# A change to a kernel

A Trainium2 kernel in raw Bass. Each change is traced through the code before it is run; then its result is given, and at the end why.

## The inputs

The reference program's inputs, by name, type and shape:

~~~text
x: float32 [64, 32, 256]
ctx_1024: float32 [64, 257, 128]
mask_BxS2_bf1: bool [64, 257]
L0_xattn_Wq: float32 [256, 2048]
L0_xattn_Wk: float32 [128, 1024]
L0_xattn_Wv: float32 [128, 1024]
L0_xattn_Wo: float32 [2048, 256]
L0_attn_Wqkv_w: float32 [768, 256]
L0_attn_Wqkv_b: float32 [768]
L0_attn_out_w: float32 [256, 256]
L0_attn_out_b: float32 [256]
L0_ffn_router_w: float32 [64, 256]
L0_ffn_w_gate: float32 [64, 256, 96]
L0_ffn_w_up: float32 [64, 256, 96]
L0_ffn_w_down: float32 [64, 96, 256]
L1_xattn_Wq: float32 [256, 2048]
L1_xattn_Wk: float32 [128, 2048]
L1_xattn_Wv: float32 [128, 2048]
L1_xattn_Wo: float32 [2048, 256]
L1_xattn_gq: float32 [128]
L1_xattn_gk: float32 [128]
L1_attn_wq_codes: float32 [256, 2048]
L1_attn_wq_scales: float32 [8, 2048]
L1_attn_bq: float32 [2048]
L1_attn_wk_codes: float32 [256, 2048]
L1_attn_wk_scales: float32 [8, 2048]
L1_attn_bk: float32 [2048]
L1_attn_wv_codes: float32 [256, 2048]
L1_attn_wv_scales: float32 [8, 2048]
L1_attn_bv: float32 [2048]
L1_attn_wo_codes: float32 [2048, 256]
L1_attn_wo_scales: float32 [64, 256]
L1_attn_bo: float32 [256]
L1_ffn_gate_w: float32 [256, 8]
L1_ffn_fc1_w: float32 [8, 256, 256]
L1_ffn_fc1_b: float32 [8, 256]
L1_ffn_fc2_w: float32 [8, 256, 256]
L1_ffn_fc2_b: float32 [8, 256]
L1_ffn_alpha: float32 [8]
~~~

## The kernel

This version passes the check below. Parts that the changes do not touch are left out, as marked.

~~~python
from contextlib import ExitStack
import concourse.bass as bass
from concourse import mybir
ALU = mybir.AluOpType
ACT = mybir.ActivationFunctionType
F32 = mybir.dt.float32
U32 = mybir.dt.uint32
AX_X = mybir.AxisListType.X
P = 128
B, T, D = 64, 32, 256
S2, DC = 257, 128
H, HD = 16, 128
KVH = 8
AH, AD = 16, 16
E0, K0, F0, CAP = 64, 8, 96, 64
FP4_ROWS = 32
E1, F1 = 8, 256
TOP = 2
NC = D // P
NT = B * T // P
BT = P // T
KEYS = B * S2
LN_EPS = 1e-5
SCALE = float(HD) ** -0.5
SLOTS = E0 * CAP
FOLDED = NC * P + D
GROUP = 512
REST = KEYS % GROUP
RK_COPIES = 4
PAIR = S2 + (S2 - 1) // P * DC
NOWHERE = SLOTS
DENSE = 2
RT = NT - DENSE
ROOM = RT * P
TILES = TOP * RT + E1 - 1
EXPERT_ROWS = E1 * ROOM + (E1 - 1) * P
# ... lines 37 to 42 stand in the diff
    def __call__(self, ins, alone=False):
        self.n += 1
        ins.then_inc(self.sem, 1)
        self.eng.wait_ge(self.sem, self.base + self.n)
        if alone:
            apart(self.eng, self.passed)
def apart(eng, passed):
    eng.sem_inc(passed, 1)
class Scope:
    def __init__(self, nc, ctx, name):
        self.nc, self.ctx, self.name, self.sems = nc, ctx, name, []
    def sb(self, name, shape, dt=F32):
        return self.ctx.enter_context(self.nc.sbuf_tensor(f"{self.name}_{name}", shape, dt))
    def ps(self, name, shape=(P, 512), dt=F32):
        return self.ctx.enter_context(self.nc.psum_tensor(f"{self.name}_{name}_ps", list(shape), dt))
    def sem(self, name):
        handle = self.ctx.enter_context(self.nc.semaphore(f"{self.name}_{name}"))
        self.sems.append(handle)
        return handle
    def pool_dma_sem(self, name):
        self.sems.append(self.nc.alloc_semaphore(name=f"{self.name}_{name}"))
        return self.sems[-1]
    def block(self):
        with self.nc.Block() as block:
            @block.sync
            def _(sp):
                for handle in self.sems:
                    sp.sem_clear(handle)
        return self.ctx.enter_context(self.nc.Block())
def begin(nc, I, x_sb, ident, folded):
    with ExitStack() as ctx:
        sc = Scope(nc, ctx, "in")
# ... lines 75 to 85 left out
        def _(sp):
# ... lines 87 to 92 left out
            sp.dma_start(x_sb[:, 0:NT, :], I["x"].rearrange("(n b) t d -> (b t) n d", b=BT)).then_inc(x_loaded, 16)
# ... lines 94 to 145 left out
class KeyNorms:
# ... lines 147 to 149 left out
    def __init__(self, sc, ident, ctxT, wk, stats, sums, rk_dram, chunks, banks=NQ, spans=(), groups=()):
# ... lines 151 to 166 left out
    def rows(c):
# ... lines 168 to 170 left out
    def keys(self, pe, c):
        n = self.rows(c)
# ... lines 173 to 178 left out
    def turn(self, pe, j):
# ... lines 180 to 183 left out
        for c in range(a, b):
            n = self.rows(c)
            ins = pe.transpose(self.rk_ps[0:H, (c - a) * P:(c - a) * P + n], self.sums[0:n, c, :], self.ident[0:n, 0:n])
        ins.then_inc(self.rk_turned, 1)
    def square(self, act, c):
        n = self.rows(c)
# ... lines 190 to 196 left out
    def root(self, act, k, from_act=True):
        a, b = self.spans[k]
        n = self.rows(b - 1)
# ... lines 200 to 211 left out
    def stat(self, dve, c, q):
        n, m = self.rows(c), self.order[c] * self.NQ + q
# ... lines 214 to 221 left out
    def add_up(self, dve, k, first=None, from_dve=True):
        a, b = self.spans[k]
        first = self.first if first is None else first
        n = self.rows(b - 1)
# ... lines 226 to 233 left out
        to = self.sums[0:n, a:b, :].rearrange("p c (h q e) -> p c q e h", q=2, e=2)
# ... lines 235 to 238 left out
    def invert(self, dve, j, roots):
        a, b = self.groups[j]
        n = self.rows(b - 1)
# ... lines 242 to 263 left out
def cross_attention(nc, I, layer, x_sb, ident, ctxT, folded, spare, rk_dram, last_cols, pairs, slots_all=None,
                    weights_all=None, slot_out=None, after=None, head=None, slot_rows=None, held=None):
    with ExitStack() as ctx:
        sc = Scope(nc, ctx, f"xa{layer}")
        G = 2
        NB = G * BT
# ... lines 270 to 276 left out
        ROWS = 8
# ... lines 278 to 280 left out
        KB = S2 // P
# ... lines 282 to 286 left out
        assert S2 == KB * P + 1 and 2 * KB == R and R <= AHEAD <= 2 * R and SR % ROWS_AT_ONCE == 0
# ... lines 288 to 304 left out
        if layer == 0:
# ... lines 306 to 310 left out
            rows, last_rows = held[:, :].rearrange("p (n k d) -> p n k d", n=ROWS, k=KB), sc.sb("last_rows", [B, DC])
            cleared, next_loaded = sc.sem("cleared"), sc.sem("next_loaded")
        else:
            q_sum, q_rms = sc.sb("q_sum", [P, G, H]), sc.sb("q_rms", [P, G, H])
            row_scale = sc.sb("row_scale", [P, G, BT, R])
# ... lines 316 to 329 left out
        last_ready, rows_loaded, ones_set = sc.sem("last_ready"), sc.sem("rows_loaded"), sc.sem("ones_set")
# ... lines 331 to 343 left out
        scored, exped = sc.sem("scored"), sc.sem("exped")
# ... lines 345 to 351 left out
        def _(sp):
            if layer == 0:
                sp.dma_start(mask_rows[:, :], I["mask_BxS2_bf1"]).then_inc(rows_loaded, 16)
                sp.dma_start(last_rows[:, :], ctx_in[:, KB * P, :]).then_inc(last_loaded, 16)
                sp.dma_start(mask[:, 0:NB, :], I["mask_BxS2_bf1"][0:NB, :].partition_broadcast(P)).then_inc(pre_loaded, 16)
                for b in range(ROWS):
                    sp.dma_start(rows[:, b], ctx_in[b:b + 1, 0:KB * P, :].rearrange("a (k p) d -> p (a k) d", p=P)
# ... lines 359 to 361 left out
                def store(item, b):
                    sp.wait_ge(ctx_kept, item + 1)
                    to = pairs[bass.ds(item, 1), :, :].rearrange("a p n -> p (a n)")
                    sp.dma_start(to[:, 0:S2], ctxT[:, bass.ds(item * S2, S2)]).then_inc(columns_stored, 16)
# ... lines 366 to 370 left out
                assert SLOTS == ITERS * CLEARS * 2 * P
                def clear(n):
                    sp.dma_start(parts[bass.ds(n, 1), :, :].rearrange("a p d -> p (a d)"), zeros).then_inc(cleared, 16)
                with sp.Fori(0, ITERS - 1) as i:
                    for b in range(NB):
# ... lines 376 to 378 left out
                        sp.dma_start(rows[:, b], ctx_in[bass.ds(item + ROWS, 1), 0:KB * P, :].rearrange(
                            "a (k p) d -> p (a k) d", p=P)).then_inc(keys_loaded[b], 16)
                        sp.dma_start(last_key[:, b, :], ctx_in[bass.ds(item + ROWS, 1), KB * P, :].broadcast_to([P, DC])
# ... lines 382 to 398 left out
            def items(i, codes=False):
                for b in range(NB):
                    item = i * NB + b
                    sp.wait_ge(mixed, item + 1)
                    sp.dma_start(pair[:, b % RING, :], pairs[bass.ds(item, 1), :, :].rearrange("a p n -> p (a n)")
                                 ).then_inc(keys_loaded[b % RING], 16)
                    sp.wait_ge(weighed, item * R)
                    for j in range(HR):
                        src = rk_dram[bass.ds(item, 1), :, j * R:(j + 1) * R, :].rearrange("a c r s -> (a c) (r s)")
# ... lines 408 to 426 left out
        def _(pe):
# ... lines 428 to 443 left out
            def turn_ctx(i, b):
# ... lines 445 to 448 left out
                for k in range(KB):
                    ins = pe.transpose(misc_ps[1][:, (half * KB + k) * P:(half * KB + k + 1) * P], rows[:, at, k, :], ident[:, :])
# ... lines 451 to 463 left out
            def score(i, s):
# ... lines 465 to 471 left out
                pe.matmul(score_ps[s % 2][:, 0:S2], qT[:, b, r * HR:(r + 1) * HR, :].rearrange("p h t -> p (h t)"),
                          columns[:, b % RING, :] if layer else ctxT[:, bass.ds((i * NB + b) * S2, S2)], start=True, stop=True).then_inc(scored, 1)
# ... lines 474 to 492 left out
            def project(i, t, heads):
                if heads.start == 0:
                    pe.wait_ge(mix_kept, i * NB + (t + 1) * BT)
# ... lines 496 to 545 left out
            if layer == 0:
                pe.wait_ge(last_loaded, 16)
                pe.transpose(score_ps[0][:, 0:B], last_rows[:, :], ident[0:B, 0:B]).then_inc(last_turned, 1)
                for b in range(CTX_AHEAD):
                    pe.wait_ge(keys_loaded[b], 32)
                    for k in range(KB):
                        ins = pe.transpose(first_ps[b][:, k * P:(k + 1) * P], rows[:, b, k, :], ident[:, :])
# ... lines 553 to 567 left out
        def _(act):
# ... lines 569 to 585 left out
            def exp(i, s):
# ... lines 587 to 590 left out
                else:
                    act.wait_ge(shifted, i * (ST // ROWS_AT_ONCE) + s // ROWS_AT_ONCE + 1)
                    scale, least = row_scale[:, b // BT, b % BT, s % R:s % R + 1], shift[:, col]
# ... lines 594 to 603 left out
            def keep_mix(i, b):
# ... lines 605 to 608 left out
                item = bass.ds(i * NB + b, 1)
# ... lines 610 to 650 left out
        def _(dve):
# ... lines 652 to 654 left out
            def row_stats(g, link):
                for t in range(G):
                    ins = dve.bn_stats(stats[:, t, :], x_sb[:, bass.ds(g * G + t, 1), :])
# ... lines 658 to 661 left out
            def normalize(g):
                dve.wait_ge(rstd_ready, g + 1)
                dve.wait_ge(x_turned, g)
                for t in range(G):
                    dve.tensor_scalar(xn[:, t, :], x_sb[:, bass.ds(g * G + t, 1), :], mv[:, t, 0:1], rstd[:, t:t + 1],
# ... lines 667 to 675 left out
            def weigh(i, s):
# ... lines 677 to 689 left out
                dve.wait_ge(scored, i * ST + s + 1)
# ... lines 691 to 693 left out
            def shift_rows(i, first):
# ... lines 695 to 697 left out
                dve.scalar_tensor_tensor(out=shift[:, cols], in0=top[:, cols], scalar=-1.0,
                                         in1=row_scale[:, b // BT, b % BT, r:r + ROWS_AT_ONCE], op0=ALU.mult, op1=ALU.mult
# ... lines 700 to 712 left out
            def add(i, t):
                dve.wait_ge(projected, i * G + t + 1)
                tile = x_sb[:, bass.ds(i * G + t, 1), :].rearrange("p a d -> p (a d)")
                dve.tensor_tensor(tile, tile, misc_ps[t][:, 0:D], ALU.add).then_inc(added, 1)
            def take(j, n):
                t, k = n % G, n // G
                tile = x_sb[:, bass.ds((j + 1) * G + t, 1), :].rearrange("p a d -> p (a d)")
# ... lines 720 to 723 left out
                dve.scalar_tensor_tensor(out=tile, in0=got[:, t, k, :], scalar=weights_all[:, bass.ds(((j + 1) * G + t) * K0 + k, 1)],
# ... lines 725 to 729 left out
            def keep_ctx(i, b):
                dve.wait_ge(ctx_turned, i * NB + (b + 1))
                apart(dve, passed)
                dve.tensor_copy(ctxT[:, bass.ds((i * NB + b) * S2, KB * P)], misc_ps[1][:, b % 2 * KB * P:(b % 2 + 1) * KB * P]
                                ).then_inc(ctx_kept, 1)
            def iteration(i, last, more):
# ... lines 736 to 751 left out
                if not last:
# ... lines 753 to 757 left out
                    assert link.n == LINKS, link.n
# ... lines 759 to 771 left out
            if layer == 0:
                dve.wait_ge(rows_loaded, 16)
# ... lines 774 to 794 left out
            assert link.n == FIRST, link.n
# ... lines 796 to 801 left out
        def _(pool):
# ... lines 803 to 809 left out
            def mask_bias(i, b, link):
# ... lines 811 to 813 left out
                link(pool.tensor_copy(valid[:, :], mask[:, bass.ds(i * NB + b, 1), :].rearrange("p a s -> p (a s)")),
# ... lines 815 to 817 left out
            def less_last(i, b):
# ... lines 819 to 822 left out
                pool.tensor_tensor(keys[:, b % RING], rows[:, b % ROWS], last_key[:, b % ROWS, :].unsqueeze(1).broadcast_to([P, KB, DC]), ALU.subtract
                                   ).then_inc(keys_ready, 1)
            def row_scales(g, link):
# ... lines 826 to 831 left out
                for b in range(BT):
# ... lines 833 to 840 left out
            def iteration(i, last, more):
# ... lines 842 to 861 left out
                assert last or link.n == LINKS, link.n
            def next_places(g):
# ... lines 864 to 867 left out
                pool.tensor_copy(places[:, :, :], slots_all[:, bass.ds(g * G, G), :]).then_inc(placed, 1)
                pool.wait_ge(placed, g)
                apart(pool, pool_passed)
            def gather(rows):
                for n in rows:
                    t, k = n // K0, n % K0
                    pool.indirect_dma_start(out=got[:, t, k, :], out_offset=None, in_=slot_out,
                                            in_offset=bass.IndirectOffsetOnAxis(ap=places[:, t, k:k + 1], axis=0),
# ... lines 876 to 896 left out
            assert link.n == FIRST, link.n
# ... lines 898 to 917 left out
def self_attention(nc, I, x_sb, ident, folded, wk_next, router):
    with ExitStack() as ctx:
        sc = Scope(nc, ctx, "sa0")
# ... lines 921 to 942 left out
        v_made, v_kept, scored, based = sc.sem("v_made"), sc.sem("v_kept"), sc.sem("scored"), sc.sem("based")
# ... lines 944 to 949 left out
        assert TURNS % 2 == 0
        def behind(n):
            return not isinstance(n, int) or n >= 0
        def tile_of(n):
            return x_sb[:, bass.ds(n, 1), :].rearrange("p a d -> p (a d)")
# ... lines 955 to 971 left out
        def _(pe):
# ... lines 973 to 991 left out
            def score(n, odd):
# ... lines 993 to 996 left out
                for c in range(NC):
                    for b in range(BT):
                        q = slice(b * T, (b + 1) * T)
                        pe.matmul(score_ps[odd][q, c * HC:(c + 1) * HC, :], qkT[:, odd, c, q],
                                  k_heads[:, odd, c * HC:(c + 1) * HC, q], start=True, stop=True).then_inc(scored, 1)
            def mix(n, odd):
# ... lines 1003 to 1006 left out
                for h in range(AH):
                    cols = slice(h * AD, (h + 1) * AD)
                    for b in range(BT):
# ... lines 1010 to 1062 left out
        def _(act):
# ... lines 1064 to 1071 left out
            def keep_v(n, odd):
                if not isinstance(n, int) or n > 1:
                    act.wait_ge(mixed, BT * (n - 1))
# ... lines 1075 to 1112 left out
        def _(dve):
# ... lines 1114 to 1121 left out
            def shift(n, odd, link):
                dve.wait_ge(scored, NC * BT * (n + 1))
# ... lines 1124 to 1127 left out
            def flip(n, odd, link):
                if not isinstance(n, int) or n > 1:
                    dve.wait_ge(mixed, BT * (n - 1))
# ... lines 1131 to 1135 left out
            def divide(n, odd):
                dve.wait_ge(mix_turned, n)
                dve.wait_ge(mixed, BT * (n + 1))
# ... lines 1139 to 1152 left out
            assert link.n == FIRST, link.n
            def turn(n, odd):
# ... lines 1155 to 1162 left out
                assert link.n == LINKS, link.n
# ... lines 1164 to 1173 left out
        def _(pool):
# ... lines 1175 to 1193 left out
            def mask_keys(n, odd):
                for c in range(NC):
                    if not isinstance(n, int) or n > 1:
                        pool.wait_ge(scored, NC * BT * (n - 1))
# ... lines 1198 to 1215 left out
def route(nc, I, x_sb, ident, router, slots_all, weights_all, slot_rows, norms_of, w_in, w_out, next_loads):
    with ExitStack() as ctx:
        sc = Scope(nc, ctx, "rt")
# ... lines 1219 to 1223 left out
        prob, rest, chosen, before = (sc.sb(n, [P, E0]) for n in ("prob", "rest", "chosen", "before"))
# ... lines 1225 to 1391 left out
        def _(pool):
# ... lines 1393 to 1409 left out
            def scatter(n):
                pool.wait_ge(places_ready, n + 1)
                apart(pool, passed)
                for k in range(K0):
                    pool.indirect_dma_start(out=slot_rows, out_offset=bass.IndirectOffsetOnAxis(ap=places[:, n % 2, k:k + 1], axis=0),
# ... lines 1415 to 1443 left out
def experts(nc, I, ident, slot_rows, slot_out, norms_of, w_in, w_out, part_in):
    with ExitStack() as ctx:
        sc = Scope(nc, ctx, "ex")
        BUF = EXPERT_RING
        TURNS = E0 // 2
        PAIR = 2
        assert PAIR * CAP == P
        rows = sc.sb("rows", [P, BUF, D])
# ... lines 1452 to 1462 left out
        rows_loaded, loaded = [sc.sem(f"rows_loaded{n}") for n in range(BUF)], [sc.sem(f"loaded{n}") for n in range(BUF)]
# ... lines 1464 to 1473 left out
        assert chunks_of(SECOND).start >= ROOTED and chunks_of(TURNS - 1).stop == late.start
# ... lines 1475 to 1480 left out
        def _(sp):
            loads = expert_loads(sp, I, w_in, w_out)
            def load_rows(t):
                sp.dma_start(rows[:, t % BUF, :], slot_rows[t * P:(t + 1) * P, :]).then_inc(rows_loaded[t % BUF], 16)
# ... lines 1485 to 1491 left out
        def _(pe):
            def turn(t):
                pe.wait_ge(rows_loaded[t % BUF], t // BUF * 16 + 16)
# ... lines 1495 to 1498 left out
                for j in range(NC):
                    ins = pe.transpose(turn_ps[:, j * P:(j + 1) * P], rows[:, t % BUF, j:D:NC], ident[:, :])
# ... lines 1501 to 1626 left out
def first_rows(sc, xn=None):
# ... lines 1628 to 1630 left out
def bridge(nc, I, x_sb, ident, ctxT, slots_all, weights_all, slot_out, wk, wv, wo, gains, norms_of, folded, wq, head):
    with ExitStack() as ctx:
        sc = Scope(nc, ctx, "br")
# ... lines 1634 to 1656 left out
        assert EARLY + 3 == len(groups) and [c for h in CHUNKS for c in CHUNKS[h]] == list(range(BRIDGE, ALL_CHUNKS))
# ... lines 1658 to 1707 left out
        def _(dve):
# ... lines 1709 to 1752 left out
            assert FIRST_ADD + SPREAD < H
        @block.gpsimd
        def _(pool):
            for t in range(G + 1):
                to = got[:, t] if t < G else next_rows(ctxT)[:, 0]
                apart(pool, passed)
                for k in range(K0):
                    pool.indirect_dma_start(out=to[:, k, :], out_offset=None, in_=slot_out,
                                            in_offset=bass.IndirectOffsetOnAxis(ap=slots_all[:, t, k:k + 1], axis=0),
# ... lines 1762 to 1771 left out
        sc = Scope(nc, ctx, "moe")
# ... lines 1773 to 1796 left out
class fp4_weights:
    def __init__(self, I, big, spare):
        self.I = I
# ... lines 1800 to 1818 left out
    def load_scales(self, sp, m, loaded):
        PARTS = P // FP4_ROWS
        name, g = self.pieces[m]
        chunks, cols = self.place(name, g)
        rows = self.I[f"L1_attn_{name}_scales"].rearrange("(c b) n -> b c n", b=PARTS)
        for b in range(PARTS):
            sp.dma_start(self.scale_slot(m)[b * FP4_ROWS:(b + 1) * FP4_ROWS, :, :],
                         rows[b][chunks, cols].partition_broadcast(FP4_ROWS)).then_inc(loaded, 16)
def self_attention_fp4(nc, I, x_sb, ident, weights, ahead, w, q, expert_rows, expert_ids):
    with ExitStack() as ctx:
        sc = Scope(nc, ctx, "sa1")
# ... lines 1830 to 1850 left out
        scored, shifted, exped, probsT_ready = (sc.sem(n) for n in ("scored", "shifted", "exped", "probsT_ready"))
# ... lines 1852 to 1855 left out
        expert_base, block_start, tile_number = sc.sb("expert_base", [P, E1]), sc.sb("block_start", [P, RT]), sc.sb("tile_number", [P, TILES])
        prob, others, chosen, before, gate, code, picked = (sc.sb("r_" + n, [P, E1]) for n in (
            "prob", "others", "chosen", "before", "gate", "code", "picked"))
# ... lines 1859 to 1861 left out
        number, numbers, no_one = sc.sb("number", [P, TOP]), sc.sb("numbers", [P, TOP], U32), sc.sb("no_one", [P, EXPERT_ROWS // P], U32)
        held, started = sc.sb("held", [P, E1, RT]), sc.sb("started", [P, 4, 2 * E1])
        passed_by, owner, passed_tiles, start_tile = sc.sb("passed_by", [P, TILES, E1]), sc.sb("owner", [P, TILES]), sc.sb(
            "passed_tiles", [P, TILES]), sc.sb("start_tile", [P, TILES])
        r_var_ready, r_rstd_ready, r_normed, r_turned, r_xnT_ready, r_routed, r_shifted, r_exped = (sc.sem("r_" + n) for n in (
            "var_ready", "rstd_ready", "normed", "turned", "xnT_ready", "routed", "shifted", "exped"))
        r_chosen, r_counted, r_placed, totalled, listed = (sc.sem(n) for n in ("r_chosen", "r_counted", "r_placed", "totalled", "listed"))
        r_const_step, r_consts_ready, r_pool_chain, gate_loaded, rows_ahead = (sc.sem(n) for n in (
            "r_const_step", "r_consts_ready", "r_pool_chain", "gate_loaded", "rows_ahead"))
        scattered = sc.pool_dma_sem("scattered")
        no_one_set, ids_cleared = sc.sem("no_one_set"), sc.sem("ids_cleared")
        route_ps = sc.ps("route")
        logits, count_ps, total_ps = route_ps[:, 0:E1], route_ps[:, E1:2 * E1], route_ps[:, 2 * E1:3 * E1]
        block = sc.block()
        pieces = weights.pieces
        assert NG == SA_GROUPS
        @block.sync
        def _(sp):
            for g in range(NG):
                weights.load_codes(sp, "wo", g, codes_loaded)
            for m in range(SCALE_SLOTS, len(pieces)):
                sp.wait_ge(scaled, m - SCALE_SLOTS + 1)
                weights.load_scales(sp, m, scales_loaded[m % SCALE_SLOTS])
            for to, what in ahead[:2]:
                sp.dma_start(to, what).then_inc(gate_loaded, 16)
            sp.wait_ge(no_one_set, 1)
            sp.dma_start(expert_ids.rearrange("(p n) a -> p (n a)", p=P), no_one[:, :]).then_inc(ids_cleared, 16)
            with nc.allow_non_contiguous_dma(reason="one bias per partition"):
                for to, what in ahead[2:]:
                    sp.dma_start(to, what).then_inc(ahead_loaded, 16)
            sp.wait_ge(ahead_loaded, 16 * len(ahead[2:]))
# ... lines 1893 to 1903 stand in the diff
                pe.wait_ge(normed, n + 1)
                pe.wait_ge(xnT_ready, n)
                for c in range(NC):
                    ins = pe.transpose(turn_ps[:, c * P:(c + 1) * P], xn[:, c * P:(c + 1) * P], ident[:, :])
                ins.then_inc(x_turned, 1)
            def turn_routed(n):
                pe.wait_ge(r_normed, n + 1)
                for c in range(NC):
                    ins = pe.transpose(turn_ps[:, D + c * P:D + (c + 1) * P], r_xn[:, c * P:(c + 1) * P], ident[:, :])
                ins.then_inc(r_turned, 1)
            def choose_experts(n):
                pe.wait_ge(r_xnT_ready, n + 1)
                for c in range(NC):
                    ins = pe.matmul(logits, r_xnT[:, c, :], w["gate_w"][:, c, :], start=(c == 0), stop=(c == NC - 1))
                ins.then_inc(r_routed, 1)
            def count(n):
                pe.wait_ge(r_chosen, n + 1)
                pe.wait_ge(r_placed, n)
                pe.matmul(count_ps, upto[:, :], chosen[:, :], start=True, stop=False)
                pe.matmul(count_ps, ones[:, :], before[:, :], start=False, stop=True).then_inc(r_counted, 1)
            def project_qk(n, first, route=False):
                pe.wait_ge(xnT_ready, n + 1)
                for g in range(NG):
                    if route and g == NG - 1:
                        turn_routed(n - 2)
                    if first:
                        pe.wait_ge(scaled, 2 * g + 2)
                    for w, ps, kept, made in ((wq, work_ps[0], q_kept, q_made), (wk, work_ps[1], k_kept, k_made)):
                        if g:
# ... lines 1933 to 1957 left out
            def score(n):
# ... lines 1959 to 1961 left out
                for h in range(H):
                    for b in range(BT):
                        q = slice(b * T, (b + 1) * T)
                        ins = pe.matmul(score_ps[q, h, :], qT[:, h, q], kT[:, h, q], start=True, stop=True)
                        if h == H - 1:
                            ins.then_inc(scored, 1)
# ... lines 1968 to 2011 left out
        def _(act):
# ... lines 2013 to 2016 left out
            def keep_k(n, g):
                act.wait_ge(scored, BT * n)
# ... lines 2019 to 2065 left out
        def _(dve):
            PLAIN_LINKS, LINKS = 6, 16
            def tile_of(n):
                return x_sb[:, bass.ds(n, 1), :].rearrange("p a d -> p (a d)")
# ... lines 2070 to 2077 left out
            def keep_q(n, g):
                dve.wait_ge(scored, BT * n)
# ... lines 2080 to 2082 left out
            def shift(n, link):
                dve.wait_ge(scored, BT * n + BT)
# ... lines 2085 to 2092 left out
            def turn_probs(n):
                dve.wait_ge(mixed, NG * n)
                for b in range(BT):
# ... lines 2096 to 2130 left out
            def place(n, link):
# ... lines 2132 to 2139 left out
                for k in range(TOP):
                    ins = dve.scalar_tensor_tensor(out=picked[:, :], in0=code[:, :], scalar=codes[:, k:k + 1], in1=gate[:, :],
                                                   op0=ALU.is_equal, op1=ALU.mult, accum_out=q["gates"][:, bass.ds(n * TOP + k, 1)])
                    link(ins)
            def list_tiles(link):
                dve.wait_ge(totalled, 1)
                link(dve.tensor_tensor(held[:, :, :], total_ps.unsqueeze(2).broadcast_to([P, E1, RT]),
                                       block_start[:, :].unsqueeze(1).broadcast_to([P, E1, RT]), ALU.is_gt))
                link(dve.tensor_reduce(started[:, 0, E1:], held[:, :, :], AX_X, ALU.add))
                for m, d in enumerate((1, 2, 4)):
                    link(dve.tensor_tensor(started[:, m + 1, E1:], started[:, m, E1:], started[:, m, E1 - d:2 * E1 - d], ALU.add))
                link(dve.tensor_tensor(passed_by[:, :, :], tile_number[:, :].unsqueeze(2).broadcast_to([P, TILES, E1]),
                                       started[:, 3, E1:].unsqueeze(1).broadcast_to([P, TILES, E1]), ALU.is_ge))
                link(dve.tensor_reduce(owner[:, :], passed_by[:, :, :], AX_X, ALU.add))
                link(dve.tensor_tensor(passed_by[:, :, :], passed_by[:, :, :],
                                       started[:, 0, E1:].unsqueeze(1).broadcast_to([P, TILES, E1]), ALU.mult))
                link(dve.tensor_reduce(passed_tiles[:, :], passed_by[:, :, :], AX_X, ALU.add))
                link(dve.scalar_tensor_tensor(out=start_tile[:, :], in0=owner[:, :], scalar=float(RT), in1=passed_tiles[:, :],
                                              op0=ALU.mult, op1=ALU.subtract))
                link(dve.tensor_tensor(start_tile[:, :], start_tile[:, :], tile_number[:, :], ALU.add))
                link(dve.tensor_scalar(q["tiles"][:, 0, 0:TILES], owner[:, :], float(E1 - 1), None, ALU.min))
                dve.tensor_scalar(q["tiles"][:, 1, 0:TILES], start_tile[:, :], float(P), None, ALU.mult).then_inc(listed, 1)
            dve.memset(before[:, :], 0.0).then_inc(r_const_step, 1)
            dve.memset(pair[:, :], -2.0).then_inc(r_const_step, 1)
            dve.memset(q["tiles"][:, :, :], 0)
# ... lines 2165 to 2174 left out
            def iteration(i, route, base):
                link = Chain(dve, dve_chain, base, passed)
                keep_q(i + 1, 0)
                shift(i, link)
                if route:
                    stats_routed(i - 1, link)
                keep_q(i + 1, 1)
                divide(i, link)
                if route:
                    normalize_routed(i - 1)
                keep_q(i + 1, 2)
                turn_probs(i)
                keep_q(i + 1, 3)
                stats_of(i + 2, link)
                if route:
                    shift_routed(i - 1)
                for g in range(NG):
                    keep_mix(i, g)
                normalize(i + 2)
                if route:
                    choose(i - 1, link)
                    place(i - 1, link)
                add(i, link)
                assert link.n == (LINKS + PLAIN_LINKS if route else PLAIN_LINKS), link.n
            iteration(0, False, 2)
            dve.wait_ge(r_const_step, 3)
            dve.wait_ge(r_consts_ready, 1)
            dve.wait_ge(gate_loaded, 32)
            with dve.Fori(1, NT - 1) as i:
                iteration(i, True, (i - 1) * (PLAIN_LINKS + LINKS) + 2 + PLAIN_LINKS)
            link = Chain(dve, dve_chain, RT * (PLAIN_LINKS + LINKS) + 2 + PLAIN_LINKS, passed)
# ... lines 2206 to 2214 stand in the diff
            pool.memset(minus_half[:, :], -0.5).then_inc(half_set, 1)
            pool.wait_ge(half_set, 1)
            def scale_of(n):
                link = Chain(pool, pool_chain, n, passed)
                pool.wait_ge(var_ready, n + 1)
                apart(pool, passed)
                rstd_of(pool, mv, rstd, minus_half, link).then_inc(rstd_ready, 1)
            scale_of(0)
            scale_of(1)
            for m, (name, g) in enumerate(pieces):
                to = weights.piece(name, g)
                if m >= SCALE_SLOTS:
                    pool.wait_ge(scales_loaded[m % SCALE_SLOTS], 16 * (P // FP4_ROWS) * (m // SCALE_SLOTS))
                if name == "wo":
                    pool.wait_ge(codes_loaded, 16 * NG)
                pool.tensor_tensor(to, to, weights.scale_slot(m), ALU.mult).then_inc(scaled, 1)
            pool.memset(ones[:, :], 1.0).then_inc(r_const_step, 1)
            pool.memset(upto[:, :], 1.0).then_inc(r_const_step, 1)
            pool.iota(expert_base[:, :], pattern=[[ROOM, E1]], base=0, channel_multiplier=0,
                      allow_small_or_imprecise_dtypes=True).then_inc(r_const_step, 1)
            pool.iota(block_start[:, :], pattern=[[P, RT]], base=0, channel_multiplier=0,
                      allow_small_or_imprecise_dtypes=True).then_inc(r_const_step, 1)
            pool.iota(tile_number[:, :], pattern=[[1, TILES]], base=0, channel_multiplier=0,
                      allow_small_or_imprecise_dtypes=True).then_inc(r_const_step, 1)
            pool.iota(number[:, :], pattern=[[ROOM, TOP]], base=-P, channel_multiplier=1,
                      allow_small_or_imprecise_dtypes=True).then_inc(r_const_step, 1)
            pool.memset(no_one[:, :], NO_ONE).then_inc(no_one_set, 1)
            pool.wait_ge(r_const_step, 9)
            pool.affine_select(out=upto[:, :], in_=upto[:, :], compare_op=ALU.is_ge, fill=0.0, base=0,
                               pattern=[[1, P]], channel_multiplier=-1).then_inc(r_consts_ready, 1)
            def scale_routed(n):
                link = Chain(pool, r_pool_chain, n, passed)
                pool.wait_ge(r_var_ready, n + 1)
                apart(pool, passed)
# ... lines 2249 to 2254 stand in the diff
                                            in_=r_xn[:, :], in_offset=None, bounds_check=E1 * ROOM - 1, oob_is_err=False
                                            ).then_inc(scattered, 16)
                    pool.indirect_dma_start(out=expert_ids, out_offset=bass.IndirectOffsetOnAxis(ap=places[:, k:k + 1], axis=0),
                                            in_=numbers[:, k:k + 1], in_offset=None, bounds_check=E1 * ROOM - 1, oob_is_err=False
                                            ).then_inc(scattered, 16)
            scale_of(2)
            pool.wait_ge(ids_cleared, 16)
            with pool.Fori(1, NT - 1) as i:
                scale_routed(i - 1)
                scale_of(i + 2)
                scatter(i - 1)
            pool.wait_ge(scattered, RT * 32 * TOP)
def expert_weights(nc, sc, I):
    w = dict(gate_w=sc.sb("gate_w", [P, NC, E1]), alpha=sc.sb("alpha", [P, E1]), fc1_b=sc.sb("fc1_b", [P, E1, F1 // P]),
             fc2_b=sc.sb("fc2_b", [E1, D]), every_b=sc.sb("every_b", [P, E1, D]),
             fc1=sc.sb("fc1", [P, E1, NC, F1]), fc2=sc.sb("fc2", [P, E1, F1 // P, D]))
    loads = [(w["gate_w"][:, :, :], I["L1_ffn_gate_w"].rearrange("(c p) e -> p c e", p=P)),
             (w["alpha"][:, :], I["L1_ffn_alpha"].partition_broadcast(P)),
             (w["fc1_b"][:, :, :], I["L1_ffn_fc1_b"].rearrange("e (f p) -> p e f", p=P)),
             (w["fc2_b"][:, :], I["L1_ffn_fc2_b"]),
             (w["every_b"][:, :, :], I["L1_ffn_fc2_b"].partition_broadcast(P)),
             (w["fc1"][:, :, :, :], I["L1_ffn_fc1_w"].rearrange("e (c p) f -> p e c f", p=P)),
             (w["fc2"][:, :, :, :], I["L1_ffn_fc2_w"].rearrange("e (c p) d -> p e c d", p=P))]
    return w, loads
def expert_queue(sc):
    return dict(ids=sc.sb("ids", [P, TILES], U32), gates=sc.sb("gates", [P, RT * TOP]),
                tiles=sc.sb("tiles", [P, 2, LIST], mybir.dt.int32), rows=sc.sb("rows", [P, ROWS_AHEAD, D]))
def per_tile(x, n=E1):
    return x.unsqueeze(2).broadcast_to([P, DENSE, n])
def last_experts(nc, I, x_sb, ident, out, w, q, expert_rows, expert_ids, expert_out):
    with ExitStack() as ctx:
        sc = Scope(nc, ctx, "ff1")
        FC = F1 // P
        KEPT = 3
        GT = DENSE
        fc1, fc2, fc1_b, fc2_b, every_b, gate_w, alpha = (w[n] for n in ("fc1", "fc2", "fc1_b", "fc2_b", "every_b", "gate_w", "alpha"))
        rows, tiles, ids = q["rows"], q["tiles"], q["ids"]
        rowsT, mid, hidden = sc.sb("rowsT", [P, 2, NC, P]), sc.sb("mid", [P, 2, F1]), sc.sb("hidden", [P, 2, FC, GT * P])
        kept = sc.sb("kept", [P, KEPT, D])
        got = sc.sb("got", [P, TOP, RT, D])
        minus_half = sc.sb("minus_half", [P, GT])
        stats, mv, rstd = sc.sb("stats", [P, GT, 6]), sc.sb("mv", [P, GT, 2]), sc.sb("rstd", [P, GT])
        xn, xnT = sc.sb("xn", [P, GT, D]), sc.sb("xnT", [P, NC, GT, P])
        prob, best, pair, others, weight = (sc.sb(n, [P, GT, E1]) for n in ("prob", "best", "pair", "others", "weight"))
        top, total, weightT = sc.sb("top", [P, GT]), sc.sb("total", [P, GT]), sc.sb("weightT", [E1, GT, P])
        turn_ps, hidden_ps = sc.ps("turn"), sc.ps("hidden")
        mid_ps = [sc.ps(f"mid{b}", [P, FC, GT * P]) for b in range(2)]
        out_ps = [sc.ps(f"out{b}", [P, GT, D]) for b in range(2)]
# ... lines 2303 to 2308 stand in the diff
        rows_turned, rowsT_ready, mid_made, mid_kept, mid_turned, hidden_ready, out_made, out_kept = (sc.sem(n) for n in (
            "rows_turned", "rowsT_ready", "mid_made", "mid_kept", "mid_turned", "hidden_ready", "out_made", "out_kept"))
        half_set, pair_set, passed, dve_chain, pool_chain = (sc.sem(n) for n in ("half_set", "pair_set", "passed", "dve_chain", "pool_chain"))
        var_ready, rstd_ready, normed, x_turned, xnT_ready, routed, shifted, exped = (sc.sem(n) for n in (
            "var_ready", "rstd_ready", "normed", "x_turned", "xnT_ready", "routed", "shifted", "exped"))
        weighed, weight_turned, weightT_ready, biased, based = (sc.sem(n) for n in (
            "weighed", "weight_turned", "weightT_ready", "biased", "based"))
        d_made, d_hidden, d_out, d_added, combined, stored = (sc.sem(n) for n in (
            "d_made", "d_hidden", "d_out", "d_added", "combined", "stored"))
        block = sc.block()
        LATE = 2
        TURN_X, ROUTE, TURN_WEIGHTS = 6, 10, 20
        def bank(e):
            return (TILES + e) % 2
# ... lines 2323 to 2332 stand in the diff
                sp.wait_ge(kept_sent[n], 16 * ((TILES - 1 - n) // KEPT + 1))
            sent = expert_out.rearrange("(k t p) d -> p k t d", k=TOP, p=P)
            for c in range(RT // 2):
                for k in range(TOP):
                    sp.dma_start(got[:, k, 2 * c:2 * c + 2, :], sent[:, k, 2 * c:2 * c + 2, :]).then_inc(got_loaded[c], 16)
            result = out.rearrange("(n b) t d -> (b t) n d", b=BT)
            def store_tiles(c):
                sp.wait_ge(combined, 2 * c + 2)
                sp.dma_start(result[:, 2 * c:2 * c + 2, :], x_sb[:, 2 * c:2 * c + 2, :]).then_inc(stored, 16)
            for c in range(RT // 2 - 1):
                store_tiles(c)
            sp.wait_ge(d_added, E1 * GT)
            sp.dma_start(result[:, RT:NT, :], x_sb[:, RT:NT, :]).then_inc(stored, 16)
            store_tiles(RT // 2 - 1)
            sp.wait_ge(stored, 16 * (RT // 2 + 1))
        @block.tensor
        def _(pe):
            owners = {}
            def load_owners(j):
                found = nc.values_load_multi_w_load_instructions(tiles[0:1, 0, j:j + 4], engines=(mybir.EngineType.PE,),
                                                                 min_val=0, max_val=E1 - 1)[1]
# ... lines 2354 to 2361 stand in the diff
                    ins = pe.transpose(turn_ps[:, c * P:(c + 1) * P], rows[:, j % ROWS_AHEAD, c * P:(c + 1) * P], ident[:, :])
                ins.then_inc(rows_turned, 1)
            def first(j):
                pe.wait_ge(rowsT_ready, j + 1)
                if j > 1:
                    pe.wait_ge(mid_kept, j - 1)
                for c in range(NC):
                    ins = pe.matmul(mid_ps[j % 2][:, 0, :], rowsT[:, j % 2, c, :],
                                    fc1[:, bass.ds(owners[j], 1), c, :].rearrange("p a f -> p (a f)"), start=(c == 0), stop=(c == NC - 1))
                ins.then_inc(mid_made, 1)
            def turn_mid(j):
                pe.wait_ge(mid_kept, j + 1)
                if j:
                    pe.wait_ge(hidden_ready, j)
                for f in range(FC):
                    ins = pe.transpose(hidden_ps[:, f * P:(f + 1) * P], mid[:, j % 2, f * P:(f + 1) * P], ident[:, :])
                ins.then_inc(mid_turned, 1)
            def second(j):
                pe.wait_ge(hidden_ready, j + 1)
                if j > 1:
                    pe.wait_ge(out_kept, j - 1)
                for f in range(FC):
                    ins = pe.matmul(out_ps[j % 2][:, 0, :], hidden[:, j % 2, f, 0:P],
                                    fc2[:, bass.ds(owners[j], 1), f, :].rearrange("p a d -> p (a d)"), start=(f == 0), stop=(f == FC - 1))
                ins.then_inc(out_made, 1)
            def turn_x():
                pe.wait_ge(normed, GT)
                for c in range(NC):
                    for t in range(GT):
                        ins = pe.transpose(x_ps[:, c, t, :], xn[:, t, c * P:(c + 1) * P], ident[:, :])
# ... lines 2392 to 2404 left out
            def dense_first(e):
                if e < 2:
                    pe.wait_ge(mid_kept, TILES - 1 + e)
# ... lines 2408 to 2414 left out
            def bias():
                pe.wait_ge(weightT_ready, 1)
                pe.wait_ge(hidden_ready, TILES)
# ... lines 2418 to 2420 left out
            def dense_second(e):
                pe.wait_ge(d_hidden, e + 1)
                if e < 2:
                    pe.wait_ge(out_kept, TILES - 1 + e)
# ... lines 2425 to 2433 left out
            for j in range(TILES):
                first(j)
                if j + 1 < TILES:
# ... lines 2437 to 2443 left out
                if j % 4 == 3 and j + 1 < TILES:
# ... lines 2445 to 2448 left out
            second(TILES - 2)
            dense_first(0)
            second(TILES - 1)
# ... lines 2452 to 2458 left out
        def _(act):
            def keep_rows(j):
                act.wait_ge(rows_turned, j + 1)
# ... lines 2462 to 2465 left out
            def gelu(j):
                owner = act.value_load(tiles[0:1, 0, j:j + 1], min_val=0, max_val=E1 - 1)
# ... lines 2468 to 2470 left out
                for f in range(FC):
                    ins = act.activation(hidden[:, j % 2, f, 0:P], hidden_ps[:, f * P:(f + 1) * P], ACT.Gelu,
                                         bias=fc1_b[:, bass.ds(owner, 1), f:f + 1].rearrange("p a f -> p (a f)"))
                ins.then_inc(hidden_ready, 1)
            def dense_gelu(e):
                if e < 2:
                    act.wait_ge(out_made, TILES - 1 + e)
# ... lines 2478 to 2485 left out
            for j in range(TILES):
                if j + 1 < TILES:
# ... lines 2488 to 2502 left out
        def _(dve):
# ... lines 2504 to 2509 left out
            def keep_out(j):
                owner = dve.value_load(tiles[0:1, 0, j:j + 1], min_val=0, max_val=E1 - 1)
                dve.wait_ge(out_made, j + 1)
                if j >= KEPT:
                    dve.wait_ge(kept_sent[j % KEPT], 16 * (j // KEPT))
                dve.tensor_tensor(kept[:, j % KEPT, :], out_ps[j % 2][:, 0, :],
                                  every_b[:, bass.ds(owner, 1), :].rearrange("p a d -> p (a d)"), ALU.add).then_inc(out_kept, 1)
# ... lines 2517 to 2569 left out
            for j in range(TILES):
                keep_mid(j)
                if j in (1, 2):
                    stats_of(j - 1)
                if j in (4, 5):
                    normalize(j - 4)
                if j == ROUTE + 1:
                    shift()
                if j == ROUTE + 4:
                    find_best()
                if j == ROUTE + 6:
                    weigh()
                if j > 1:
                    keep_out(j - 2)
            for j in range(TILES - 2, TILES):
                keep_out(j)
            add_bias()
            for e in range(E1):
                add(e)
                if e >= LATE:
                    for t in range(2 * (e - LATE), 2 * (e - LATE) + 2):
                        combine(t)
            for t in range(2 * (E1 - LATE), RT):
                combine(t)
        @block.gpsimd
        def _(pool):
            link = Chain(pool, pool_chain, 0, passed)
            pool.memset(minus_half[:, :], -0.5).then_inc(half_set, 1)
            pool.wait_ge(half_set, 1)
            pool.wait_ge(var_ready, GT)
            apart(pool, passed)
# ... lines 2601 to 2608 stand in the diff
                                        in_=kept[:, j % KEPT, :], in_offset=None, bounds_check=TOP * ROOM - 1, oob_is_err=False
                                        ).then_inc(kept_sent[j % KEPT], 16)
            for n in range(KEPT):
                pool.wait_ge(kept_sent[n], 16 * ((TILES - 1 - n) // KEPT + 1))
def build(nc, I, out):
    with ExitStack() as ctx:
        sc = Scope(nc, ctx, "all")
        x_sb, ident = sc.sb("x", [P, NT + 2, D]), sc.sb("ident", [P, P])
        big, spare = sc.sb("big", [P, KEYS]), sc.sb("spare", [P, NC * H * HD])
        last_cols = sc.sb("last_cols", [P, B])
        sa1 = fp4_weights(I, big, spare)
        with ExitStack() as cross:
            sc = Scope(nc, cross, "cross")
            rk_dram = nc.dram_tensor("rk", (B, RK_COPIES, H, S2), F32).ap()
            slot_rows = nc.dram_tensor("slot_rows", (SLOTS, D), F32).ap()
            slot_out = nc.dram_tensor("slot_out", (SLOTS + 1, D), F32).ap()
            pairs = nc.dram_tensor("pairs", (B, P, PAIR), F32).ap()
            ctxT, folded = big, sc.sb("folded", [P, H, FOLDED])
            begin(nc, I, x_sb, ident, folded)
            head = first_rows(Scope(nc, cross, "first"), x_sb[:, NT:, :])
            slots_all, weights_all = sc.sb("slots", [P, NT + 2, K0], U32), sc.sb("weights", [P, NT * K0])
            with ExitStack() as moe:
                sc = Scope(nc, moe, "moe_w")
                wk = sc.sb("wk1", [P, H * HD])
                cross_attention(nc, I, 0, x_sb, ident, ctxT, folded, spare, None, last_cols, pairs, slot_out=slot_out,
                                slot_rows=slot_rows, held=wk)
                router = sc.sb("router", [E0, D])
                self_attention(nc, I, x_sb, ident, folded, wk, router)
                routed_experts(nc, I, x_sb, ident, ctxT, rk_dram, folded, spare, wk, router, slot_rows, slot_out, slots_all, weights_all, head)
            cross_attention(nc, I, 1, x_sb, ident, ctxT, folded, spare, rk_dram, last_cols, pairs, slots_all, weights_all, slot_out,
# ... lines 2639 to 2642 left out
        expert_rows = pairs.rearrange("b p n -> (b p n)")[0:EXPERT_ROWS * D].rearrange("(r d) -> r d", d=D)
        expert_ids = nc.dram_tensor("expert_ids", (EXPERT_ROWS, 1), U32).ap()
        expert_out = nc.dram_tensor("expert_out", (TOP * ROOM, D), F32).ap()
        self_attention_fp4(nc, I, x_sb, ident, sa1, loads, w, q, expert_rows, expert_ids)
        last_experts(nc, I, x_sb, ident, out, w, q, expert_rows, expert_ids, expert_out)
# ... lines 2648 to 2675 left out
~~~

## The check

Each version is built for the chip and then run in the instruction-level simulator with its race detector on. The run must end, and the outputs must be finite and agree with the reference within bounds. A version can fail by a data race, a semaphore race, a deadlock, NaN or inf, wrong values, a read of memory that it has not written, or a refusal by the build. The simulator fills memory that was never written with NaN and refuses most reads of bytes that still belong to an earlier tile.

## Change 1, to the kernel above

~~~diff
--- before.py
+++ after.py
@@ -37,6 +37,7 @@
 LIST = TILES + -TILES % 4
 NO_ONE = 65535
 ROWS_AHEAD = 6
+FIRST_ROWS = 3
 class Chain:
     def __init__(self, eng, sem, base=0, passed=None):
         self.eng, self.sem, self.base, self.passed, self.n = eng, sem, base, passed, 0
@@ -1893,11 +1894,10 @@
             sp.wait_ge(listed, 1)
             sp.wait_ge(ids_cleared, 16)
             sp.wait_ge(scattered, RT * 32 * TOP)
-            for j in range(ROWS_AHEAD):
+            for j in range(FIRST_ROWS):
                 start = sp.value_load(q["tiles"][0:1, 1, j:j + 1], min_val=0, max_val=EXPERT_ROWS - P)
                 sp.dma_start(q["rows"][:, j, :], expert_rows[bass.ds(start, P), :]).then_inc(rows_ahead, 16)
-                sp.dma_start(q["ids"][:, j:j + 1], expert_ids[bass.ds(start, P), :]).then_inc(rows_ahead, 16)
-            sp.wait_ge(rows_ahead, 32 * ROWS_AHEAD)
+            sp.wait_ge(rows_ahead, 16 * FIRST_ROWS)
         @block.tensor
         def _(pe):
             def turn_x(n):
@@ -2206,9 +2206,9 @@
             shift(NT - 1, link)
             divide(NT - 1, link)
             turn_probs(NT - 1)
-            list_tiles(link)
             for g in range(NG):
                 keep_mix(NT - 1, g)
+            list_tiles(link)
             add(NT - 1, link)
         @block.gpsimd
         def _(pool):
@@ -2249,6 +2249,7 @@
                 rstd_of(pool, r_mv, r_rstd, minus_half, link).then_inc(r_rstd_ready, 1)
             def scatter(n):
                 pool.wait_ge(r_placed, n + 1)
+                pool.wait_ge(scored, BT * (n + 3))
                 apart(pool, passed)
                 for k in range(TOP):
                     pool.indirect_dma_start(out=expert_rows, out_offset=bass.IndirectOffsetOnAxis(ap=places[:, k:k + 1], axis=0),
@@ -2303,6 +2304,7 @@
         x_ps, route_ps = sc.ps("x", [P, NC, GT, P]), sc.ps("route")
         bias_ps = hidden_ps[:, :].rearrange("p (t d) -> p t d", t=GT)
         rows_loaded = [sc.sem(f"rows_loaded{n}") for n in range(ROWS_AHEAD)]
+        ids_loaded = [sc.sem(f"ids_loaded{n}") for n in range(ROWS_AHEAD)]
         kept_sent = [sc.pool_dma_sem(f"kept_sent{n}") for n in range(KEPT)]
         got_loaded = [sc.sem(f"got_loaded{c}") for c in range(RT // 2)]
         warmed = sc.sb("warmed", [P, 1])
@@ -2323,10 +2325,16 @@
         @block.sync
         def _(sp):
             def load(j):
-                sp.wait_ge(rows_turned, j - ROWS_AHEAD + 1)
                 start = sp.value_load(tiles[0:1, 1, j:j + 1], min_val=0, max_val=EXPERT_ROWS - P)
-                sp.dma_start(rows[:, j % ROWS_AHEAD, :], expert_rows[bass.ds(start, P), :]).then_inc(rows_loaded[j % ROWS_AHEAD], 16)
-                sp.dma_start(ids[:, j:j + 1], expert_ids[bass.ds(start, P), :]).then_inc(rows_loaded[j % ROWS_AHEAD], 16)
+                if j >= FIRST_ROWS:
+                    if j >= ROWS_AHEAD:
+                        sp.wait_ge(rows_turned, j - ROWS_AHEAD + 1)
+                    sp.dma_start(rows[:, j % ROWS_AHEAD, :], expert_rows[bass.ds(start, P), :]).then_inc(rows_loaded[j % ROWS_AHEAD], 16)
+                sp.dma_start(ids[:, j:j + 1], expert_ids[bass.ds(start, P), :]).then_inc(ids_loaded[j % ROWS_AHEAD], 16)
+            for j in range(FIRST_ROWS, ROWS_AHEAD):
+                load(j)
+            for j in range(FIRST_ROWS):
+                load(j)
             for j in range(ROWS_AHEAD, TILES):
                 load(j)
             for n in range(KEPT):
@@ -2354,8 +2362,8 @@
                 for m in range(4):
                     owners[j + m] = found[m]
             def turn_rows(j):
-                if j >= ROWS_AHEAD:
-                    pe.wait_ge(rows_loaded[j % ROWS_AHEAD], 32 * (j // ROWS_AHEAD))
+                if j >= FIRST_ROWS:
+                    pe.wait_ge(rows_loaded[j % ROWS_AHEAD], 16 * (j // ROWS_AHEAD + (j % ROWS_AHEAD >= FIRST_ROWS)))
                 if j:
                     pe.wait_ge(rowsT_ready, j)
                 for c in range(NC):
@@ -2601,8 +2609,7 @@
             link(pool.tensor_scalar(rstd[:, :], mv[:, :, 1], LN_EPS, None, ALU.add))
             pool.tensor_tensor(rstd[:, :], rstd[:, :], minus_half[:, :], ALU.pow).then_inc(rstd_ready, 1)
             for j in range(TILES):
-                if j >= ROWS_AHEAD:
-                    pool.wait_ge(rows_loaded[j % ROWS_AHEAD], 32 * (j // ROWS_AHEAD))
+                pool.wait_ge(ids_loaded[j % ROWS_AHEAD], 16 * (j // ROWS_AHEAD + 1))
                 pool.wait_ge(out_kept, j + 1)
                 apart(pool, passed)
                 pool.indirect_dma_start(out=expert_out, out_offset=bass.IndirectOffsetOnAxis(ap=ids[:, j:j + 1], axis=0),
~~~

### Trace

1. Hunks in diff order.
- Hunk 1 adds `FIRST_ROWS = 3`.
- Hunk 2 (`self_attention_fp4`, sync): three row loads into `q["rows"]` instead of six, no `ids` loads, and the wait on `rows_ahead` is now 16 * FIRST_ROWS.
- Hunk 3 (vector): `list_tiles(link)` moves behind the `keep_mix(NT - 1, g)` loop.
- Hunk 4 (pool): `scatter(n)` also waits `scored` for BT * (n + 3).
- Hunk 5 adds six semaphores `ids_loaded`.
- Hunk 6 (`last_experts`, sync): `load(j)` puts rows on `rows_loaded[j % 6]` and ids on `ids_loaded[j % 6]`. The order of calls is 3, 4, 5, then 0, 1, 2, then 6 to 34.
- Hunk 7: `turn_rows` waits on `rows_loaded` from j = 3 with a new count.
- Hunk 8: the pool waits on `ids_loaded` before each scatter of `kept`.

2. Constants. NT = 16, RT = 14, ROOM = 1792, TILES = 2*14 + 7 = 35, LIST = 36, EXPERT_ROWS = 15232. ROWS_AHEAD stays 6.

3. Hunk 2. Three DMAs of 16 make 48, and the wait is 16 * 3 = 48. They are issued behind `sp.wait_ge(scattered, RT * 32 * TOP)`, so every scattered row has landed. `ids` columns 0 to 2 are no longer filled here. Hunk 6 fills them through `load(0)`, `load(1)`, `load(2)`, where the rows DMA is skipped by `if j >= FIRST_ROWS`. All 35 ids columns are therefore written, under the same name `ids = q["ids"]`.

4. Hunk 3. Can the move deadlock? `list_tiles` waits `totalled` ≥ 1. In the old order that wait passed before any `keep_mix(15, g)`, so the total product does not depend on those copies. `keep_mix` depends on the mixes, and `listed`, the product of the moved block, is awaited by sync in the printed lines. The tensor part between is left out, but nothing printed on it waits for `listed`. The chain count is unchanged: `keep_mix` takes no `link`, so `list_tiles` and `add` use the same consecutive numbers as before.

5. Hunk 4. `score(n)` raises `scored` at h == H - 1 for each b, four times per tile, 64 in all. The pool loop runs i = 1 to 14.
- i = 1: `scatter(0)` waits for 12, that is score(2).
- i = 7: `scatter(6)` waits for 36, score(8).
- i = 14: `scatter(13)` waits for 64, score(15), the last one. It can be reached.

Is there a cycle? Score(i+1) needs `keep_q(i + 1, g)`, which the vector engine does in iteration i, and xn of tile i+1, whose rstd came from `scale_of(i + 1)` one pool iteration earlier. `turn_routed(i - 1)` needs `scale_routed(i - 1)`, which stands ahead of the scatter in the same pool iteration. If a left-out wait in `place(i - 1)` looks for scatter(i-2), that scatter wants score(i), and the vector engine has already passed `shift(i)`, which waits for BT * i + BT. If `normalize_routed(i)` looks for scatter(i-1), it stands after `shift(i + 1)`, which waits for the same score. No cycle appears in the printed lines.

6. Hunk 7, row counts. Slots 0 to 2 get their first increment at j = 6, 7, 8: the wait is 16 * (1 + 0) = 16. Slot 3 gets 16 at j = 3, wait 16 * (0 + 1) = 16; at j = 9 the wait is 32. The last, j = 34, is slot 4: 16 * (5 + 1) = 96, from j = 4, 10, 16, 22, 28, 34, six DMAs, 96. The counts agree.

Can two rows DMAs of one slot be in flight together? `load(12)` waits `rows_turned` ≥ 7. The seventh turn is `turn_rows(6)`, behind `rows_loaded[0]` ≥ 16. So row DMA 6 has landed before row DMA 12 is issued. For `load(9)`, `rows_turned` ≥ 4 includes `turn_rows(3)`, behind `rows_loaded[3]` ≥ 16. For `load(6)`, row 0 came in the earlier block, waited for there. The row buffers and their semaphores hold.

7. Hunk 8, ids counts. Slot 0: j = 0 waits 16, j = 6 waits 32, j = 30 waits 96, with six DMAs at 0, 6, 12, 18, 24, 30. Slot 5: j = 29 waits 80, five DMAs. As totals they are right.

8. What keeps ids DMA j - 6 and ids DMA j apart? In the old code both DMAs of a tile raised `rows_loaded[j % 6]`, and `turn_rows(j)` waited for 32 per round. `rows_turned` therefore covered the ids of the tile too, and the next load of the slot was issued only afterwards. Now `turn_rows` waits for rows only. The sole waiter on `ids_loaded` is the pool, and sync waits on nothing that the pool raises before its loads are finished: `kept_sent` is awaited after the load loop.

9. First trips by hand. Sync issues rows 3, ids 3, rows 4, ids 4, rows 5, ids 5, ids 0, ids 1, ids 2. Then `load(6)` does `sp.wait_ge(rows_turned, 1)`. The first turn is `turn_rows(0)`: `if j >= FIRST_ROWS` is false and `if j` is false, so it has no wait on any load of this block. `rows_turned` can be 1 before ids 0 was even issued. Sync goes on to issue rows 6 and ids 6, the latter with `.then_inc(ids_loaded[0], 16)`, while ids 0 with the same semaphore may still be in flight.

10. Does the queue order save it? Both come from SP. The Trainium skill's DMA page says that completion is not FIFO per issuing engine, that a transfer raises its semaphore piecewise from up to 16 engines, and that two DMAs in flight sharing one semaphore let a wait pass before the first has landed. The pool's first wait is `pool.wait_ge(ids_loaded[0], 16)`. It can be met by some engines' increments of ids 0 plus some of ids 6. Then the scatter for j = 0 reads `ids[:, 0:1]` with part of its partitions not landed.

11. Could `out_kept` order it? The pool also waits `out_kept` ≥ 1 for j = 0. That chain runs through `turn_rows(0)`, `first(0)`, `second(0)`, `keep_out(0)`, none of which waits on ids. So in time ids 0 has probably landed, but nothing orders it. In the middle, `load(15)` waits `rows_turned` ≥ 10, which of itself proves rows 9 but not ids 9, both on slot 3; and at the end `load(34)` stands the same against ids 28.

12. Remaining places. Ids columns are distinct per j, so no write hits another. Six more semaphores are cleared by `sc.block()` like the rest. No SBUF or PSUM is added. `value_load` before the `rows_turned` wait reads `tiles`, which was finished in the previous block.

13. Weighing. Steps 3 to 7 give no fault in data or counts. Steps 8 to 11 leave a wait on `ids_loaded[0]` that increments of tile 0 and tile 6 can both meet. The related unordered read of ids is a consequence of that same wait. Final values would probably be right by timing, so the detector is what should object, first at slot 0 with tiles 0 and 6. The forecast is a semaphore race.

Verdict before the run: it fails with a semaphore race (chance of passing: 13 in 100).

### Result

The version failed with a semaphore race.

~~~text
SemaphoreRace: Pool (I-21384) waits for semaphore $149 ff1_ids_loaded0 >= 16, which can be met by SP (I-17345) (incremented it to 16) and also by SP (I-17387) (incremented it to 32): on hardware the wait may pass after either.
~~~

## Trying a fix

Step 9 found it: the pool's wait on `ids_loaded[0]` (`ff1_ids_loaded0` >= 16) can be met by the load of ids 0 (to 16) or of ids 6 (to 32). Sync must see the slot's previous ids load landed before issuing the next, for all six slots.

~~~diff
--- before.py
+++ after.py
@@ -2331,4 +2331,6 @@
                         sp.wait_ge(rows_turned, j - ROWS_AHEAD + 1)
                     sp.dma_start(rows[:, j % ROWS_AHEAD, :], expert_rows[bass.ds(start, P), :]).then_inc(rows_loaded[j % ROWS_AHEAD], 16)
+                if j >= ROWS_AHEAD:
+                    sp.wait_ge(ids_loaded[j % ROWS_AHEAD], 16 * (j // ROWS_AHEAD))
                 sp.dma_start(ids[:, j:j + 1], expert_ids[bass.ds(start, P), :]).then_inc(ids_loaded[j % ROWS_AHEAD], 16)
             for j in range(FIRST_ROWS, ROWS_AHEAD):
~~~

Ids 6 now waits for 16, ids 12 for 32 and ids 34 for 80, so each increment follows those that the pool's earlier wait counted. Sync waits only for DMAs that it has already issued, so no cycle arises, and rows still go out ahead of this wait. No semaphore or memory is added. Step 6 holds for the rows; what remains is a fault hidden in left-out lines, such as the moved `list_tiles` or the `scored` wait. Chance of passing: 88 in 100.

The patched version passed the check.

The pass confirms that the new wait removes the reported race; the patched version was not run on a chip. The patch cures the fault. "Sync must see" is too strong: an increment ordered after the pool's wait would also be safe. Given up is some overlap: row loads after tile j now stand behind the landing of ids j - 6. The moved `list_tiles` and the `scored` wait were not tested alone.

## Why change 1 failed

For a wait for at least a count, an uncounted increment is safe when it is ordered after the wait, or after the increments that the wait counted. That rule of semaphore ordering decides the case. Before the change, the first six ids were awaited in the earlier block, and `turn_rows` later waited for rows and ids together, so `rows_turned` covered both.

A chip could be harmed: the Trainium skill's DMA page says two in-flight DMAs sharing a semaphore can let a wait pass before the first has fully landed. The scatter could then read indices that have not landed. The `out_kept` chain does not wait for ids 0, so it does not order that landing; the failing version was not run on a chip.

The trace in hindsight. The forecast was right, and by the true cause. Steps 8 and 9 decided it and hold. Recounted and correct: 48 for the first rows, 96 for slot 4 at j = 34, 96 and 80 for the ids waits, 12, 36 and 64 for `scored`. Step 5 rests partly on left-out lines of `place` and `normalize_routed`, and step 4 on the left-out tensor part. The patched version keeps the moved `list_tiles` and the new `scored` wait, so under this check neither hangs. The unordered ids read of steps 11 and 13 is the same fault, and the patched version does not have it.

To carry over. When a DMA is moved off a shared semaphore onto its own rotating set, check that its issuer waits, before each reuse, for the previous round's transfer to land or for something that follows the consumer's wait on that round; a wait that covered both transfers before may now cover only one.
